# A change to a kernel

A Trainium2 kernel in raw Bass. Each change is traced through the code before it is run; then its result is given, and at the end why.

## The inputs

From the reference program:

~~~python
kernel_name = 'mk_recurrent_d1_jaxref_r4_9e49bf'
~~~

The reference program's inputs, by name, type and shape:

~~~text
L0_attn_hidden_states: float32 [4, 512, 512]
L0_attn_slope_rate: float32 [16, 1, 1]
L0_attn_w_qkv: float32 [6144, 512]
L0_attn_w_gate: float32 [2048, 512]
L0_attn_w_out: float32 [512, 2048]
L0_attn_norm_w: float32 [2048]
L0_ffn_router_weight: float32 [64, 512]
L0_ffn_router_bias: float32 [64]
L0_ffn_expert_bias: float32 [64, 512]
~~~

## The kernel

This version passes the check below. Parts that the changes do not touch are left out, as marked.

~~~python
from contextlib import ExitStack
import concourse.bass as bass
from concourse import mybir
F32 = mybir.dt.float32
F32R = mybir.dt.float32r
ALU = mybir.AluOpType
ACT = mybir.ActivationFunctionType
AX = mybir.AxisListType
NB = 4
T = 512
H = 512
NH = 16
HD = 128
NE = 64
C = 128
NPAIR = NH // 2
CYC = 2 * NPAIR
SLOTS = 28
DQW = 2 * C
# ... lines 20 to 23 left out
NXT = 4
X11, X21, X22, XT3, XT1, XT2, XT4 = range(7)
A11, A12, AS1, AS2, AS3, AS4, A22 = range(7)
PROD = {1: (A11, X11), 2: (A12, X21), 3: (AS4, X22), 4: (A22, XT4), 5: (AS1, XT1), 6: (AS2, XT2), 7: (AS3, XT3)}
GV, GQ0, GG, GQ1 = range(4)
def build(nc, x, wp, small, rw, eb, out):
    with ExitStack() as ctx:
        def sb(name, shape, dt=F32):
            return ctx.enter_context(nc.sbuf_tensor(name, shape, dt))
# ... lines 33 to 36 left out
        dxh = nc.dram_tensor("dxh", (128, 14, T), F32, kind="Internal").ap()
        dxl = nc.dram_tensor("dxl", (128, 14, T), F32, kind="Internal").ap()
        dgd = nc.dram_tensor("dgd", (NB, T, H), F32, kind="Internal").ap()
        XH = sb("XH", [128, 14, T], F32R)
        XL = sb("XL", [128, 14, T], F32R)
        WH = sb("WH", [128, 2, 7 * 256], F32R)
        WL = sb("WL", [128, 2, 7 * 256], F32R)
        STG = sb("STG", [128, 3, 1024])
        ST = sb("ST", [128, 1024])
        OH = sb("OH", [128, 1024], F32R)
        OL = sb("OL", [128, 1024], F32R)
        Y = sb("Y", [128, 2, 4, H])
        Q = sb("Q", [128, 2, T])
        K = sb("K", [128, 2, T])
        G = sb("G", [128, 2, 2, T])
        VT = sb("VT", [128, 2, 2, T])
# ... lines 53 to 59 stand in the diff
        GL = sb("GL", [128, 2, 2, T], F32R)
        SS = sb("SS", [128, 2, T])
        DQ = sb("DQ", [128, NH, DQW])
        XR = sb("XR", [128, NXT, H])
        RX = sb("RX", [128, 4, 2, NE], F32R)
        EH = sb("EH", [128, H], F32R)
        EL = sb("EL", [128, H], F32R)
        LG = sb("LG", [128, T])
        WT = sb("WT", [128, 2, T], F32R)
# ... lines 69 to 77 left out
        KE = sb("KE", [128, NH])
# ... lines 79 to 87 left out
        PT = pb("PT")
        PO = pb("PO")
        PX = pb("PX")
        prog = {e: [] for e in ("pe", "act", "dve", "pool", "sp")}
# ... lines 92 to 99 left out
        s_xb = [dsem(f"s_xb{i}") for i in range(7)]
# ... lines 101 to 108 left out
        s_v = [dsem(f"s_v{i}") for i in range(2)]
        s_k = [dsem(f"s_k{i}") for i in range(2)]
        s_sm = dsem("s_sm")
        s_rw = dsem("s_rw")
        s_eb = dsem("s_eb")
        s_out = [dsem(f"s_out{i}") for i in range(NXT)]
        def raw(e, f):
            prog[e].append(f)
        def op(e, f):
            s = done[e]
            count[s.name] += 1
            prog[e].append(lambda eng: f(eng).then_inc(s, 1))
            return s, count[s.name]
        def dma(s, f, e="sp"):
            count[s.name] += 16
            prog[e].append(lambda eng: f(eng).then_inc(s, 16))
            return s, count[s.name]
        def wait(e, *tokens):
            for t in tokens:
                if t and t[1] > waited[e].get(t[0].name, 0):
                    waited[e][t[0].name] = t[1]
                    prog[e].append(lambda eng, t=t: eng.wait_ge(t[0], t[1]))
        def f32(ap):
            return ap.bitcast(F32)
        def mm3(eng, o, ah, al, bh, bl_, first, last, skip=False):
            eng.matmul(o, ah, bh, start=first, stop=False, skip_group_check=skip)
            eng.matmul(o, ah, bl_, start=False, stop=False, skip_group_check=skip)
            return eng.matmul(o, al, bh, start=False, stop=last, skip_group_check=skip)
        def chunk(k):
# ... lines 138 to 144 stand in the diff
            a = op("dve", lambda e: e.memset(sv[:, :], 0.0))
            wait("act", a)
            tk["sv"] = op("act", lambda e: e.activation(sv[:, :], sv[:, :], ACT.Exp))
            wait("pe", tk["zero"])
            def pe(e):
                for _ in range(WARM):
# ... lines 151 to 156 left out
            tk["ident"] = op("pool", lambda e: e.affine_select(
                out=ident[:, :], in_=ident[:, :], compare_op=ALU.not_equal, fill=1.0, base=0,
                pattern=[[-1, 128]], channel_multiplier=1))
            a = op("pool", lambda e: e.memset(neg, 0.0))
            wait("pool", a)
            tk["neg"] = op("pool", lambda e: e.affine_select(
                out=neg, in_=neg, compare_op=ALU.not_equal, fill=-1.0, base=0,
                pattern=[[-1, 128]], channel_multiplier=1))
            a = op("pool", lambda e: e.iota(ixq[:, 0:C], [[-1, C]], base=0, channel_multiplier=1,
                                            allow_small_or_imprecise_dtypes=True))
            wait("pool", a)
            op("pool", lambda e: e.tensor_scalar(ixq[:, 0:C], ixq[:, 0:C], 0.0, None, ALU.min))
            op("pool", lambda e: e.iota(ixq[:, C:2 * C], [[-1, C]], base=-1, channel_multiplier=0,
                                        allow_small_or_imprecise_dtypes=True))
            op("pool", lambda e: e.memset(ones[:, :], 1.0))
            tk["ix"] = op("pool", lambda e: e.iota(ik[:, :], [[0, 1]], base=1 - C, channel_multiplier=1,
                                                   allow_small_or_imprecise_dtypes=True))
            tk["half"] = tk["ix"]
        def decays(lo, hi):
            wait("act", tk["sl"], tk["ix"])
            for h in range(lo, hi):
                a = op("act", lambda e, h=h: e.activation(DQ[:, h, :], ixq, ACT.Exp, scale=SL[:, h:h + 1]))
                tk["decay", h] = a
        def decays_masked(lo, hi):
            hs = slice(lo, hi)
            wait("pool", tk["decay", hi - 1])
            a = op("pool", lambda e: e.affine_select(
                out=DQ[:, hs, 0:C], in_=DQ[:, hs, 0:C], compare_op=ALU.is_ge, fill=0.0, base=0,
                pattern=[[0, hi - lo], [1, C]], channel_multiplier=-1))
            for h in range(lo, hi):
                tk["dq", h] = a
        def end_decays():
            tk["ke"] = op("act", lambda e: e.activation(KE[:, :], SL, ACT.Exp, scale=ik[:, 0:1]))
            wait("act", tk["sv"])
            op("act", lambda e: e.activation(sv[:, :], sv[:, :], ACT.Silu))
        def keep_warm(*tokens):
            wait("pe", *tokens)
            def pe(e):
                for _ in range(WARM):
# ... lines 196 to 200 left out
            tk["bs_free", i] = op("pe", lambda e: e.matmul(BS[i][:, :], zero[:, 0:128], zero, start=True, stop=True))
        def small_load():
            tk["sl"] = tk["nw"] = tk["rb"] = dma(s_sm, lambda e: e.dma_start(SMALL[:, :], small))
        RW = LG[:, 0:4 * NE].rearrange("p (a e) -> p a e", a=4)
        EB = SQ
        def router_loads():
# ... lines 207 to 219 stand in the diff
            k = xr_next[0] % NXT
            xr_next[0] += 1
            wait("sp", xr_free[k], *more)
            return XR[:, k, :], dma(s_x[k], lambda e: e.dma_start(XR[:, k, :], x[b, t * 128:(t + 1) * 128, :])), k
        def x_stats(h, t, tiles):
            wait("dve", tk.get("rs"))
            for i, (ap, tok, k) in enumerate(tiles):
# ... lines 227 to 232 left out
            a = op("dve", lambda e: e.tensor_scalar(ve[:, 0, :], mv[:, h, t, :, 1], LN_EPS, None, ALU.add))
# ... lines 234 to 236 left out
        def normed(h, t, i, dst, src):
            return op("dve", lambda e: e.tensor_scalar(dst, src, mv[:, h, t, i, 0:1], rs[:, h, t, i:i + 1],
                                                       ALU.subtract, ALU.mult))
        def x_norm(h, t, tiles):
            (a0, tok0, _), (a1, tok1, _) = tiles
# ... lines 242 to 244 left out
            n0 = normed(h, t, 0, a0, a0)
            wait("act", a, tok1, tk["rs", h, t])
            n1 = op("act", lambda e: e.activation(a1, a1, ACT.Identity, bias=nb[:, t:t + 1],
                                                  scale=rs[:, h, t, 1:2]))
            tk["xn", h, t] = (n0, n1)
        def first_stats(b, ts, tiles):
            u = ts[0] // 2
            made = []
            for i, t in enumerate(ts):
                wait("dve", tiles[t][1])
                made.append(op("dve", lambda e, i=i, t=t: e.bn_stats(st6[:, 2 * u + i, :], tiles[t][0])))
            for i, t in enumerate(ts):
                wait("dve", made[i])
                a = op("dve", lambda e, i=i, t=t: e.bn_aggr(mv[:, 0, t, b, :], st6[:, 2 * u + i, :]))
            wait("dve", a, tk.get(("ve_read", u)))
            s = slice(ts[0], ts[1] + 1)
            a = op("dve", lambda e: e.tensor_scalar(ve[:, u, :], mv[:, 0, s, b, 1], LN_EPS, None, ALU.add))
# ... lines 262 to 266 left out
        def first_norm0(t, tile):
            wait("dve", tk["rs", 0, t, 0])
            return normed(0, t, 0, tile[0], tile[0])
        def first_norm1(ts, tiles):
            s = slice(ts[0], ts[1] + 1)
# ... lines 272 to 275 left out
            for t in ts:
                ap, tok, k = tiles[t]
                wait("act", tok)
                tk["n1", t] = op("act", lambda e, t=t, ap=ap: e.activation(
                    ap, ap, ACT.Identity, bias=nb[:, t:t + 1], scale=rs[:, 0, t, 1:2]))
        def first_turn(tile, bank, *tokens):
# ... lines 282 to 287 left out
            if tile[2] is not None:
                xr_free[tile[2]] = d
            return d
        def first_a(t, bank, d):
            s = slice(t * 128, (t + 1) * 128)
            a = bank[:, :].rearrange("p (k n) -> p k n", k=4)
            wait("act", d)
            ha = op("act", lambda e: e.activation(XH[:, 0:4, s], a, ACT.Copy))
            tk["ca", t] = op("act", lambda e: e.activation(
                Y[:, 0, t, :].rearrange("p (k n) -> p k n", k=4), a, ACT.Copy))
            wait("dve", tk["ca", t])
            tk["xa", 0, t] = op("dve", lambda e: e.tensor_tensor(XL[:, 0:4, s], a, f32(XH[:, 0:4, s]), ALU.subtract))
        def first_blocks(t, t0, t1, bank, more, *tokens):
            wait("pe", tk["n1", t], tk["neg"], *tokens)
            a, b = t0[t][0], t1[t][0]
            def pe(e):
                for k in range(2):
                    e.transpose(bank[:, chunk(k)], b[:, chunk(2 + k)], ident[:, :])
                for o, pos, sub in ((bank[:, 256:512], b[:, 256:512], b), (more[:, 0:256], b, a)):
                    for k in range(2):
                        e.matmul(o[:, chunk(k)], pos[:, chunk(k)], ident[:, :], start=True, stop=False)
                        m = e.matmul(o[:, chunk(k)], sub[:, chunk(k)], neg, start=False, stop=True)
                return m
            tk["d1", t] = d = op("pe", pe)
            xr_free[t1[t][2]] = d
        mixes = tuple(a.rearrange("p (k n) -> p k n", k=4) for a in (
            K[:, 0, :], K[:, 1, :], V[:, 0, :, :].rearrange("p k n -> p (k n)"),
            V[:, 1, :, :].rearrange("p k n -> p (k n)")))
        def first_views(t, bank, more):
            return (slice(t * 128, (t + 1) * 128), bank[:, :].rearrange("p (k n) -> p k n", k=4),
                    more[:, 0:256].rearrange("p (k n) -> p k n", k=2), mixes[t])
        def first_mix(t, bank, more):
            s, b, m, tt = first_views(t, bank, more)
            at_ = Y[:, 0, t, :].rearrange("p (k n) -> p k n", k=4)
            wait("dve", tk["d1", t], tk["ca", t])
            a = op("dve", lambda e: e.tensor_tensor(tt[:, 0:2, :], b[:, 2:4, :], at_[:, 0:2, :], ALU.add))
            wait("dve", a)
            wait("act", a)
            a = op("dve", lambda e: e.tensor_tensor(tt[:, 2:4, :], at_[:, 2:4, :], tt[:, 0:2, :], ALU.subtract))
            tk["hb", t] = op("act", lambda e: e.activation(XH[:, 4:8, s], b, ACT.Copy))
            tk["hm", t] = op("act", lambda e: e.activation(XH[:, 8:10, s], m, ACT.Copy))
            wait("act", a)
            tk["ht", t] = op("act", lambda e: e.activation(XH[:, 10:14, s], tt, ACT.Copy))
        def first_low(t, bank, more):
            s, b, m, tt = first_views(t, bank, more)
            wait("dve", tk["hm", t])
            tk["xb0", t] = op("dve", lambda e: e.tensor_tensor(XL[:, 4:8, s], b, f32(XH[:, 4:8, s]), ALU.subtract))
            tk["xm0", t] = op("dve", lambda e: e.tensor_tensor(XL[:, 8:10, s], m, f32(XH[:, 8:10, s]), ALU.subtract))
            en = "pool" if t < 3 else "dve"
            wait(en, tk["ht", t])
            tk["xt", 0, t] = op(en, lambda e: e.tensor_tensor(XL[:, 10:14, s], tt, f32(XH[:, 10:14, s]), ALU.subtract))
        def first_tokens(xb):
            for t in range(4):
                if xb < 2:
# ... lines 342 to 352 left out
        def w_load(n, e="act"):
# ... lines 354 to 357 left out
        def w_sums(g):
            c, k = divmod(g, 4)
            n = 5 * c + k
            src = STG[:, n % 3, :]
            a11, a12, a21, a22 = (src[:, i * 256:(i + 1) * 256] for i in range(4))
            s1, s2, s3, s4 = (ST[:, i * 256:(i + 1) * 256] for i in range(4))
            wait("pool", tk["stg", n], tk.get("st_h"), tk.get("st_l"))
# ... lines 365 to 371 left out
        W_PARTS = [(0, 2, "stg", 0, 2), (2, 5, "s3", 0, 3), (5, 6, "s4", 3, 4), (6, 7, "stg", 3, 4)]
        def w_parts(g, which):
# ... lines 374 to 376 left out
            for i in which:
                b0, b1, of, s0, s1 = W_PARTS[i]
                dst = slice(b0 * 256, b1 * 256)
                src = (STG[:, n % 3, :] if of == "stg" else ST)[:, s0 * 256:s1 * 256]
                old = [tk.get(("prod", g - 2, q)) for q, (wb, _) in PROD.items() if b0 <= wb < b1]
                wait("act", tk["stg", n] if of == "stg" else tk[of, g], *old)
                a = op("act", lambda e, dst=dst, src=src: e.activation(WH[:, u, dst], src, ACT.Copy))
# ... lines 384 to 386 left out
                a = op("pool", lambda e, dst=dst, src=src: e.tensor_tensor(
                    WL[:, u, dst], src, f32(WH[:, u, dst]), ALU.subtract))
                if of != "stg":
                    tk["st_l"] = a
                for b in range(b0, b1):
# ... lines 392 to 394 left out
        def o_parts(c):
            n = 5 * c + 4
            src = STG[:, n % 3, :]
            wait("act", tk["stg", n], tk.get(("y", c - 1, 0, 3)), tk.get(("y", c - 1, 1, 3)))
            a = op("act", lambda e: e.activation(OH[:, :], src, ACT.Copy))
            wait("pool", a)
            tk["o", c] = a = op("pool", lambda e: e.tensor_tensor(OL[:, :], src, f32(OH[:, :]), ALU.subtract))
            stg_free[n % 3] = (a,)
        def product(g, q):
# ... lines 404 to 406 left out
            wb, xb = PROD[q]
# ... lines 408 to 411 left out
            if h:
                wait("pe", tk["xb", xb])
            else:
                wait("pe", *first_tokens(xb))
            if q == 1:
                wait("pe", tk.get("ba_free"))
            elif q == 5:
                wait("pe", *tk.get("bd_free", ()))
# ... lines 420 to 427 left out
            def pe(e):
                for kt in range(2):
                    w = slice(wb * 256 + kt * 128, wb * 256 + (kt + 1) * 128)
                    i = mm3(e, bank[:, :], WH[:, u, w], WL[:, u, w], XH[:, 2 * xb + kt, :], XL[:, 2 * xb + kt, :],
# ... lines 432 to 434 left out
            if h == 0 and c == NPAIR - 1 and k == 3:
                x_block(xb, d)
            if q == 1:
                wait("act", d, tk.get(("bs_free", g % 2)))
                tk["seed", g] = op("act", lambda e: e.activation(chain[:, :], BA[:, :], ACT.Copy))
# ... lines 440 to 443 left out
            elif q == 7:
                dst = place(g, 1, 1)
                wait("act", d, *place_free(g, 1, 1))
                tk["u3", g] = a = op("act", lambda e: e.activation(dst, chain[:, :], ACT.Copy))
                wait("dve", a, tk["prod", g, 5])
                tk["c22", g] = op("dve", lambda e: e.tensor_tensor(dst, dst, BD[:, :], ALU.add))
                later.append((evict, (g, 1, 1, None, tk["c22", g])))
            elif q == 3:
                dst = place(g, 0, 1)
                wait("dve", d, tk["u2", g])
                a = op("dve", lambda e: e.tensor_tensor(dst, dst, BD[:, :], ALU.add))
# ... lines 455 to 458 left out
        def keep_u2(g, chain, d):
            dst = place(g, 0, 1)
            wait("act", d, *place_free(g, 0, 1))
            tk["u2", g] = op("act", lambda e: e.activation(dst, chain[:, :], ACT.Copy))
        def q_at(c, r, b):
            return ST[:, b * T:(b + 1) * T] if c == CYC - 1 and r else Q[:, b, :]
        def k_at(c, r, b):
            return STG[:, 2, b * T:(b + 1) * T] if c == CYC - 1 and r else K[:, b, :]
# ... lines 467 to 473 left out
        def place_free(g, o, b):
            k = kind(g)
            if k == GV:
                return (tk.get(("vt_read", o, b)),)
            if k == GG:
                return (tk.get(("g_read", o, b), ()),)
            if k == GQ1 and g // 4 == CYC - 1:
                return (tk["st_h"], tk["st_l"]) if o else stg_free[2]
            return tk.get(("q_read" if o else "k_read", b), ())
        def evict(g, o, b, bank, tok):
            c, k = g // 4, kind(g)
            dst = place(g, o, b)
            func = ACT.Sigmoid if k == GG else ACT.Silu
            src = dst if bank is None else bank[:, :]
# ... lines 488 to 490 left out
            a = op("act", lambda e: e.activation(dst, src, func))
# ... lines 492 to 494 left out
                tk["g", c, o, b] = a
            else:
                tk["q" if o else "k", c, int(k == GQ1), b] = a
            return a
        def squares_turn(to, src, n):
            return op("dve", lambda e: e.transpose(to.rearrange("p (q k j) -> p q k j", q=4, k=n),
# ... lines 501 to 515 stand in the diff
            wait("pe", tk["q", c, r, b], tk["k", c, r, b], *tk.get("ps", ()))
            def pe(e):
                for k in range(4):
                    m = e.matmul(PS[:, chunk(k)], kk[:, chunk(k)], q[:, chunk(k)], start=(k == 0), stop=True,
                                 skip_group_check=True)
                return m
            d = op("pe", pe)
            tk["score", b] = d
            tk["k_read", b] = (d, tk.get(("turned", b)))
            wait("dve", d, tk["dq", h], tk.get(("p_read", b)), tk["k_move", b])
            tk["p", b] = op("dve", lambda e: e.tensor_tensor(
                P[:, b, :].rearrange("p (k m) -> p k m", k=4), PS[:, :].rearrange("p (k m) -> p k m", k=4),
                DQ[:, h, 0:C].unsqueeze(1).to_broadcast([128, 4, C]), ALU.mult))
            tk["ps"] = (tk["p", b],)
        def k_place(c, b):
            if c == CYC - 1:
                return DQ[:, 2 * b:2 * b + 2, :].rearrange("p a n -> p (a n)")[:, 0:3 * C]
            return P[:, b, 0:3 * C]
        def k_turn(c, r, b):
            wait("dve", tk["k", c, r, b], tk.get(("p_read", b)), tk.get(("k_move", b)))
            to = k_place(c, b)
# ... lines 537 to 556 stand in the diff
            for i in (1, 2):
                wait("dve", a)
                a = op("dve", lambda e, i=i: e.scalar_tensor_tensor(KV[:, i, :], KV[:, i - 1, :], past,
                                                                    PT[:, chunk(i)], ALU.mult, ALU.add))
            tk["kv"] = a
            tk["pt"] = (a,)
        def inter(c, r, b):
            h = 2 * (c % NPAIR) + r
            q = q_at(c, r, b)
            wait("pe", tk["kv"], *tk.get("po", ()))
            def pe(e):
                for k in (1, 2, 3):
                    m = e.matmul(PO[:, chunk(k)], KV[:, k - 1, :], q[:, chunk(k)], start=(k == 1), stop=False,
                                 skip_group_check=True)
                return m
            tk["inter"] = d = op("pe", pe)
            tk["q_read", b] = (d,)
            wait("dve", d)
            o = PO[:, C:4 * C].rearrange("p (k m) -> p k m", k=3)
# ... lines 576 to 585 stand in the diff
            tk["p_read", b] = d
            tk["v_read", b] = d
        def save(c, r, b):
# ... lines 589 to 598 stand in the diff
                a = op("pool", lambda e: e.tensor_copy(SS[:, b, :], SQ[:, :]))
            else:
                wait("pool", tk["ss", b])
                a = op("pool", lambda e: e.tensor_tensor(SS[:, b, :], SS[:, b, :], SQ[:, :], ALU.add))
            tk["ss", b] = tk["sq_read"] = a
        def gate(c, r, b):
            late = c == CYC - 1 and not r
            gf = G[:, r, b, :]
            o = VT[:, r, b, :] if late else PO[:, :]
            h = 2 * (c % NPAIR) + r
            wait("dve", tk["kept", r, b] if late else tk["out", c, r, b], tk["g", c, r, b], tk["nw"])
# ... lines 610 to 618 stand in the diff
            wait("dve", tk["gh", r, b])
            tk["gl", r, b] = tk["g_read", r, b] = op("dve", lambda e: e.tensor_tensor(
                GL[:, r, b, :], G[:, r, b, :], f32(GH[:, r, b, :]), ALU.subtract))
        def ypart(c, b, t, bank=None):
            bank, free = bank or (PX, tk.get("px", ()))
            wait("pe", tk["gl", 0, b], tk["gl", 1, b], tk["o", c], *free)
            def pe(e):
                s = slice(t * 128, (t + 1) * 128)
                for r in range(2):
                    o = slice(r * 512, (r + 1) * 512)
# ... lines 629 to 631 left out
            dst = Y[:, b, t, :]
            wait("dve", d)
            if c % NPAIR == 0:
                wait("dve", tk.get(("y_read", b, t)))
                a = op("dve", lambda e: e.tensor_copy(dst, bank[:, :]))
            else:
                wait("dve", tk["ya", b, t])
                a = op("dve", lambda e: e.tensor_tensor(dst, dst, bank[:, :], ALU.add))
# ... lines 640 to 642 left out
        def seed(b, t, bank, *free):
            wait("act", tk["ya", b, t], *free)
            tk["seeded", b, t] = op("act", lambda e: e.activation(bank[:, :], Y[:, b, t, :], ACT.Copy))
        def seed_after(b, t, bank, key):
            seed(b, t, bank, tk[key])
        def ypart_half(c, r, b, t, bank):
            wait("pe", tk["gl", r, b], tk["o", c], tk["seeded", b, t])
            s, o = slice(t * 128, (t + 1) * 128), slice(r * 512, (r + 1) * 512)
# ... lines 651 to 657 left out
        def ffn_logits(h, b):
            wait("pe", tk["router"], *tk.get("px", ()))
            if h:
                wait("pe", *[tk["xb", i] for i in range(7)])
# ... lines 662 to 664 left out
            def pe(e):
                for n, (kt, i) in enumerate(terms):
                    w = RX[:, kt, :, :].rearrange("p k e -> p (k e)")
                    e.matmul(PX[:, :], w, XH[:, i, :], start=(n == 0), stop=False)
                    m = e.matmul(PX[:, :], w, XL[:, i, :], start=False, stop=(n == len(terms) - 1))
                return m
            d = op("pe", pe)
            wait("act", d, tk["rb"], tk.get("lg_read"), tk["router"])
            tk["lg"] = op("act", lambda e: e.activation(LG[:, :], PX[:, :], ACT.Identity, bias=RB[:, 0:1]))
            tk["px"] = (tk["lg"],)
        def ffn_max(b):
            wait("pe", tk["lg"], *tk.get("px", ()))
# ... lines 677 to 681 left out
            src = PX[:, :].rearrange("p (t k e) -> p t k e", t=4, k=2)
            wait("dve", d)
            dve_chain(lambda e: e.tensor_copy(SC[:, :, :], src[:, :, 0, :]))
            tk["px"] = (dve_chain(lambda e: e.tensor_tensor(SC[:, :, :], SC[:, :, :], src[:, :, 1, :], ALU.add)),)
            dve_chain(lambda e: e.tensor_reduce(mx[:, :], SC[:, :, :], AX.X, ALU.max))
            tk["lx"] = op("dve", lambda e: e.tensor_tensor(
                L, SC[:, :, :], mx[:, :].unsqueeze(2).to_broadcast([128, 4, NE]), ALU.subtract))
# ... lines 689 to 691 left out
        def ffn_scores(b):
            wait("dve", tk["le"])
            dve_chain(lambda e: e.tensor_reduce(zs[:, :], L, AX.X, ALU.add))
# ... lines 695 to 703 left out
        def ffn_weights(b):
            wait("dve", tk["l"], tk.get(("sw_read", b)))
            op("dve", lambda e: e.tensor_reduce(sw[:, b, :], M8[:, :, :], AX.X, ALU.add))
            dve_chain(lambda e: e.tensor_tensor(SC[:, :, :], SC[:, :, :], L, ALU.subtract))
            wx = LG[:, :].rearrange("p (t k e) -> p t k e", t=4, k=2)
            dve_chain(lambda e: e.tensor_copy(wx[:, :, 0, :].bitcast(F32R), SC[:, :, :]))
            tk["wx"] = op("dve", lambda e: e.tensor_tensor(wx[:, :, 1, :], SC[:, :, :], wx[:, :, 0, :], ALU.subtract))
        def ffn_turn(b):
            wait("pe", tk["wx"], *tk.get("px", ()))
            def pe(e):
                for t in range(4):
                    s = slice(t * 128, (t + 1) * 128)
# ... lines 716 to 719 left out
            wait("act", d, tk.get(("wt_read", b)))
            tk["wt", b] = op("act", lambda e: e.activation(WT[:, b, :], PX[:, :], ACT.Copy))
            tk["px"] = (tk["wt", b],)
        def rms(b):
            tk["px"] = (rms_in(b, PX, 0, tk.get("px", ())),)
        def rms_in(b, bank, at_, free):
            wait("pe", tk["ss", b], *free)
# ... lines 727 to 733 left out
            src = bank[:, at_:at_ + 16].rearrange("p (t n) -> p t n", t=4)[:, :, 0]
            wait("dve", d, tk.get("rr_made"))
            a = op("dve", lambda e: e.tensor_scalar(sv[:, :], src, 1.0 / (NH * HD), RMS_EPS, ALU.mult, ALU.add))
            wait("pool", a, *[tk.get(("y_read", b, t)) for t in range(4)])
            tk["rr", b] = tk["rr_made"] = op("pool", lambda e: e.tensor_tensor(rr[:, b, :], sv[:, :], half_[:, :], ALU.pow))
            return a
        g_tiles = {}
        def g_tile_load(h, b, t):
# ... lines 742 to 753 stand in the diff
                e.matmul(PX[:, :], w, EH[:, :], start=True, stop=False)
# ... lines 755 to 765 stand in the diff
                dgd[2 * h + b, t * 128:(t + 1) * 128, :], dst), "act")
# ... lines 767 to 782 stand in the diff
            tk["y_read", b, t] = a = op("dve", lambda e: e.scalar_tensor_tensor(
                ga, bank[:, :], rr[:, b, t:t + 1], ga, ALU.mult, ALU.mult))
            wait(en, a, xtok)
            a = op(en, lambda e: e.tensor_tensor(xa, xa, ga, ALU.add))
            wait("sp", a)
            return dma(s, lambda e: e.dma_start(out[2 + b, t * 128:(t + 1) * 128, :], xa))
        U = XR[:, 2:4, :].rearrange("p a n -> p (a n)")[:, 0:7 * C].rearrange("p (k n) -> p k n", k=7)
        UH = WT[:, :, :].rearrange("p a n -> p (a n)")[:, 0:7 * C].rearrange("p (k n) -> p k n", k=7)
# ... lines 791 to 798 left out
        def unit_turn(t, kk):
            tiles = tile_of[1, t]
            wait("pe", tk["ident"], *tk["xn", 1, t], *tk.get("px", ()))
            def pe(e):
                for i, (b, kt) in enumerate(((0, kk), (0, kk + 2), (1, kk + 2), (1, kk))):
                    m = e.transpose(PX[:, chunk(i)], tiles[b][0][:, chunk(kt)], ident[:, :])
                return m
            d = op("pe", pe)
            if kk:
                for ap, tok, k in tiles:
                    xr_free[k] = d
            wait("act", d, xr_free[2], xr_free[3])
            tk["ua"] = op("act", lambda e: e.activation(
# ... lines 812 to 825 stand in the diff
            wait("act", tk["um"], tk.get("uh_free"), tk["wt_read", 0], tk["wt_read", 1])
# ... lines 827 to 843 stand in the diff
        def inserts(s):
            for f, a in at.pop(s, ()):
                f(*a)
        later = []
        def flush():
            while later:
# ... lines 850 to 863 stand in the diff
            for b, ss in (((0, (38, 40, 42, 44)), (1, (46, 48, 50, 52))) if c + 2 < CYC else
                          ((0, (38, 39, 40, 41)), (1, (42, 43, 44, 45)))):
                for t, s in enumerate(ss):
                    plan(base + s, ypart, c, b, t)
        def last_heads(c, base):
            v_steps(c, base)
            for s, f, r, b in ((10, k_turn, 0, 0), (14, k_scale, 0, 0), (14, scores, 0, 0),
# ... lines 871 to 879 left out
                plan(base + s, f, c, r, b)
            plan(base + 18, tail_load, 0, lambda: (xr_free[0],), XR[:, 0, :], XR[:, 1, :])
            plan(base + 18, tail_load, 1, lambda: (xr_free[2],), XR[:, 2, :], XR[:, 3, :])
            plan(base + 23, tail_load, 2, lambda: (*tk["q_read", 0], *tk["q_read", 1]), Q[:, 0, :], Q[:, 1, :])
            plan(base + 23, tail_load, 3, lambda: (*tk["k_read", 0], *tk["k_read", 1]), K[:, 0, :], K[:, 1, :])
            plan(base + 24, tail_load, 4, lambda: stg_free[0], STG[:, 0, 0:T], STG[:, 0, T:2 * T])
            plan(base + 22, seed_after, 0, 0, PX, ("ya", 1, 3))
            plan(base + 22, seed_after, 0, 1, BS[0], ("bs_free", 0))
            plan(base + 26, seed_after, 0, 2, BA, "ba_free")
            plan(base + 26, seed_after, 0, 3, PS, ("p", 1))
        tails = {}
        def tail_load(i, free, xa, ga):
            b, t = divmod(i, 4)
            f = free()
            wait("sp", *f)
            xt = dma(s_tx[i], lambda e: e.dma_start(xa, x[2 + b, t * 128:(t + 1) * 128, :]))
            tails[i] = (xa, xt), (ga, g_load(1, b, t, ga, s_tg[i]))
        tile_of = {}
        def load_tiles(h, t):
            tile_of[h, t] = [x_tile(2 * h + i, t) for i in range(2)]
        plan(3, w_load, 3)
# ... lines 901 to 909 stand in the diff
                    s = SLOTS * c + 7 * k + (k == 0)
                    plan(s + 2, w_sums, g + 2)
                    plan(s + 3, w_parts, g + 2, (0,))
                    plan(s + 4, w_parts, g + 2, (1,))
# ... lines 914 to 920 stand in the diff
            for b in range(2):
                base = SLOTS * ((NPAIR + 1) * h + b)
                for s, f, *a in ((27, ffn_logits, h, b), (29, ffn_max, b), (33, ffn_exp, b), (36, ffn_scores, b),
                                 (39, ffn_weights, b), (45, ffn_turn, b)):
                    plan(base + s, f, *a)
                if h == 0:
                    lo, hi = (EARLY, 10) if b == 0 else (10, NH)
                    plan(base + 33, decays, lo, hi)
# ... lines 929 to 946 stand in the diff
            xt = x_tile(b, t)
            k = xr_next[0] % NXT
            xr_next[0] += 1
# ... lines 950 to 962 stand in the diff
        t1 = [x_tile(1, t) for t in range(4)]
        for n in range(3):
            w_load(n, "sp")
        constants()
        first_stats(0, (0, 1), t0)
        first_stats(0, (2, 3), t0)
        d0 = []
        banks0 = (PS, PT, PO, PX)
# ... lines 971 to 980 left out
        first_a(1, PT, d0[1])
# ... lines 982 to 985 left out
        first_a(2, PO, d0[2])
        first_a(3, PX, d0[3])
        pairs = ((BD, BS[1]), (PS, BS[0]), (PT, PX), (PO, BS[1]))
        free = ((), (tk["xa", 0, 0],), (tk["xa", 0, 1], tk["xa", 0, 3]), (tk["xa", 0, 2],))
        for t in range(3):
            first_blocks(t, t0, t1, *pairs[t], *free[t])
# ... lines 992 to 994 left out
        first_blocks(3, t0, t1, *pairs[3], *free[3], tk["xm0", 0])
# ... lines 996 to 1002 left out
        product(0, 2)
        clear(1, tk["xm0", 3])
        w_parts(0, (2, 3))
        w_parts(1, (0,))
        w_sums(1)
        plan(2, w_parts, 1, (1,))
# ... lines 1009 to 1016 stand in the diff
                tk["g_read", o, b] = tk["d1", 3]
        for g in range(4 * CYC):
            c, k = divmod(g, 4)
            s = SLOTS * c + 7 * k
            h = c // NPAIR
            last = g + 1 == 4 * CYC
            for i, (n, q) in enumerate(((g, 6), (g, 5), (g, 2), (g, 7), (g + 1, 1), (g, 4), (g, 3))):
# ... lines 1024 to 1030 left out
        base = SLOTS * (CYC - 1)
        c = CYC - 1
        tail_load(5, lambda: stg_free[1], STG[:, 1, 0:T], STG[:, 1, T:2 * T])
        tail_load(6, lambda: (*tk["k_read", 0], *tk["k_read", 1]), STG[:, 2, 0:T], STG[:, 2, T:2 * T])
        tail_load(7, lambda: (*tk["q_read", 0], tk["p_read", 0]), ST[:, 0:T], P[:, 0, :])
        banks = (PX, BS[0], BA, PS, BS[1], BD, PO, PX)
# ... lines 1037 to 1049 left out
        rms_in(0, PT, 0, tk["pt"])
# ... lines 1051 to 1057 left out
        seed(1, 2, PO, *tk["po"])
# ... lines 1059 to 1065 left out
        rms_in(1, PT, 16, (tk["rr", 0],))
# ... lines 1067 to 1073 left out
        wait("sp", *ends)
        for i in range(NXT):
            if count[s_out[i].name]:
                wait("sp", (s_out[i], count[s_out[i].name]))
        with nc.Block() as block:
            @block.tensor
            def _(eng):
# ... lines 1081 to 1083 left out
            def _(eng):
# ... lines 1085 to 1087 left out
            def _(eng):
# ... lines 1089 to 1091 left out
            def _(eng):
# ... lines 1093 to 1095 left out
            def _(eng):
                for f in prog["sp"]:
# ... lines 1098 to 1135 left out
~~~

## The check

Each version is built for the chip and then run in the instruction-level simulator with its race detector on. The run must end, and the outputs must be finite and agree with the reference within bounds. A version can fail by a data race, a semaphore race, a deadlock, NaN or inf, wrong values, a read of memory that it has not written, or a refusal by the build. The simulator fills memory that was never written with NaN and refuses most reads of bytes that still belong to an earlier tile. The race detector takes semaphore waits and drains, with what follows from them, as order. Queue order serves between TensorE's matmuls and transposes, except in the row-tile case below; on another engine it does not order a compute instruction's write after an earlier compute instruction's read, whatever the distance. It also counts as data races, when nothing orders them, two engines on one PSUM bank and 32-partition quadrant, reads included; two matmuls from different row tiles of one tiling mode into one bank and quadrant; and two Pool instructions in which different Q7 cores both read or both write the same 16 partitions, the cores being counted from each operand's start partition. A wait on an engine's compute instruction covers its earlier compute instructions. Most reads of SBUF or PSUM bytes last written under another tensor's name are refused, padding included.

## Change 1, to the kernel above

~~~diff
--- before.py
+++ after.py
@@ -53,7 +53,8 @@
         V = sb("V", [128, 2, 4, C])
         P = sb("P", [128, 2, T])
         VB = sb("VB", [128, T])
-        KD = sb("KD", [128, 2, 3 * C])
+        KN = sb("KN", [128, 3 * C])
+        KD = sb("KD", [128, 3 * C])
         KV = sb("KV", [128, 3, C])
         SQ = sb("SQ", [128, T])
         GH = sb("GH", [128, 2, 2, T], F32R)
@@ -138,7 +139,7 @@
             return slice(k * C, (k + 1) * C)
         zero = P[:, 1, :]
         ixq = DQ[:, NH - 1, :]
-        neg = KD[:, 0, 0:128]
+        neg = KD[:, 0:128]
         tk = {}
         def constants():
             tk["zero"] = op("dve", lambda e: e.memset(zero, 0.0))
@@ -207,13 +208,12 @@
             tk["rw"] = dma(s_rw, lambda e: e.dma_start(RW, rw))
             for k in range(2):
                 tk["eb"] = dma(s_eb, lambda e, k=k: e.dma_start(EB[k * NE:(k + 1) * NE, :], eb))
-        def router_parts():
+        def router_parts(k):
+            src, parts = ((RW, (RX[:, :, 0, :], RX[:, :, 1, :])), (EB[:, :], (EH[:, :], EL[:, :])))[k]
             wait("dve", tk["rw"], tk["eb"])
-            op("dve", lambda e: e.tensor_copy(RX[:, :, 0, :], RW))
-            a = op("dve", lambda e: e.tensor_copy(EH[:, :], EB[:, :]))
+            a = op("dve", lambda e: e.tensor_copy(parts[0], src))
             wait("dve", a)
-            op("dve", lambda e: e.tensor_tensor(RX[:, :, 1, :], RW, f32(RX[:, :, 0, :]), ALU.subtract))
-            tk["router"] = op("dve", lambda e: e.tensor_tensor(EL[:, :], EB[:, :], f32(EH[:, :]), ALU.subtract))
+            tk["router"] = op("dve", lambda e: e.tensor_tensor(parts[1], src, f32(parts[0]), ALU.subtract))
         xr_free = [None] * NXT
         xr_next = [0]
         def x_tile(b, t, *more):
@@ -501,15 +501,21 @@
                                                    src.rearrange("p (k i q) -> p q k i", k=n, q=4)))
         def squares_move(s, to, src):
             for a in range(4):
-                p = slice(32 * a, 32 * (a + 1))
-                d = dma(s, lambda e, p=p: e.dma_start(to[:, :, p], src[p, :]))
+                d = dma(s, lambda e, a=a: e.dma_start(to(a), src[32 * a:32 * (a + 1), :]))
             return d
+        def v_at(c, r, b):
+            if c == CYC - 1 and r:
+                return DQ[:, 4 + 2 * b:6 + 2 * b, :].rearrange("p a (k n) -> p (a k) n", n=C)
+            return V[:, b, :, :]
         def v_turn(c, r, b):
             wait("dve", tk["vt", c, r, b], tk.get("vb_free"))
             tk["vt_read", r, b] = tk["v_turned"] = squares_turn(VB[:, :], VT[:, r, b, :], 4)
         def v_move(c, r, b):
-            wait("sp", tk["v_turned"], tk.get(("v_read", b)), *tk.pop(("v_first", b), ()))
-            tk["vb_free"] = tk["v", c, r, b] = squares_move(s_v[b], V[:, b, :, :], VB)
+            wait("sp", tk["v_turned"], *tk.pop(("v_first", b), ()))
+            if c < CYC - 1 or not r:
+                wait("sp", tk.get(("v_read", b)))
+            to = v_at(c, r, b)
+            tk["vb_free"] = tk["v", c, r, b] = squares_move(s_v[b], lambda a: to[:, :, 32 * a:32 * (a + 1)], VB)
         def scores(c, r, b):
             h = 2 * (c % NPAIR) + r
             q, kk = q_at(c, r, b), k_at(c, r, b)
@@ -537,20 +543,24 @@
             d = squares_turn(to, k_at(c, r, b)[:, 0:3 * C], 3)
             tk["turned", b] = d
             tk["k_read", b] = (d, tk.get(("score", b)))
-            wait("sp", d, tk["state", b])
-            tk["k_move", b] = squares_move(s_k[b], KD[:, b, :].rearrange("p (k n) -> p k n", k=3), to)
+            wait("sp", d, tk.get("kd"))
+            tk["k_move", b] = squares_move(s_k[b], lambda a: KN[:, 3 * 32 * a:3 * 32 * (a + 1)].rearrange(
+                "p (k n) -> p k n", k=3), to.rearrange("p (q n) -> p q n", q=4))
         def k_scale(c, r, b):
             h = 2 * (c % NPAIR) + r
-            wait("act", tk["k_move", b], tk["ke"])
-            tk["kd", b] = op("act", lambda e: e.activation(KD[:, b, :], KD[:, b, :], ACT.Copy, scale=KE[:, h:h + 1]))
+            wait("act", tk["k_move", b], tk["ke"], tk["state"])
+            tk["kd"] = op("act", lambda e: e.activation(
+                KD[:, :].rearrange("t (k a j) -> t k a j", k=3, a=4),
+                KN[:, :].rearrange("t (a k j) -> t k a j", a=4, k=3), ACT.Copy, scale=KE[:, h:h + 1]))
         def states(c, r, b):
             h = 2 * (c % NPAIR) + r
-            wait("pe", tk["kd", b], tk["v", c, r, b], *tk["pt"])
+            v = v_at(c, r, b)
+            wait("pe", tk["kd"], tk["v", c, r, b], *tk["pt"])
             def pe(e):
                 for i in range(3):
-                    m = e.matmul(PT[:, chunk(i)], KD[:, b, chunk(i)], V[:, b, i, :], start=True, stop=True)
+                    m = e.matmul(PT[:, chunk(i)], KD[:, chunk(i)], v[:, i, :], start=True, stop=True)
                 return m
-            tk["state", b] = s = op("pe", pe)
+            tk["state"] = s = op("pe", pe)
             past = DQ[:, h, 2 * C - 1:2 * C]
             wait("dve", s, tk.get("inter"), tk["dq", h])
             a = op("dve", lambda e: e.tensor_copy(KV[:, 0, :], PT[:, chunk(0)]))
@@ -576,10 +586,11 @@
             tk["scaled"] = op("dve", lambda e: e.tensor_tensor(
                 o, o, DQ[:, h, C:2 * C].unsqueeze(1).to_broadcast([128, 3, C]), ALU.mult))
         def intra(c, r, b):
+            v = v_at(c, r, b)
             wait("pe", tk["scaled"], tk["p", b], tk["v", c, r, b])
             def pe(e):
                 for k in range(4):
-                    m = e.matmul(PO[:, chunk(k)], V[:, b, k, :], P[:, b, chunk(k)], start=False, stop=True,
+                    m = e.matmul(PO[:, chunk(k)], v[:, k, :], P[:, b, chunk(k)], start=False, stop=True,
                                  skip_group_check=True)
                 return m
             tk["out", c, r, b] = d = op("pe", pe)
@@ -589,10 +600,10 @@
             wait("act", tk["out", c, r, b], tk["vt_read", r, b])
             tk["kept", r, b] = op("act", lambda e: e.activation(VT[:, r, b, :], PO[:, :], ACT.Copy))
             squares(c, r, b)
-        def squares(c, r, b):
+        def squares(c, r, b, *gated):
             wait("act", tk["out", c, r, b], tk.get("sq_read"))
             q = op("act", lambda e: e.activation(SQ[:, :], PO[:, :], ACT.Square))
-            tk["po"] = (q,)
+            tk["po"] = (q, *gated)
             wait("pool", q)
             if c % NPAIR == 0 and r == 0:
                 wait("pool", tk.get(("rms", b)))
@@ -610,9 +621,9 @@
             tk["gf", r, b] = op("dve", lambda e: e.scalar_tensor_tensor(gf, o, NW[:, h:h + 1], gf,
                                                                         ALU.mult, ALU.mult))
         def gate_high(c, r, b):
+            if c + 1 < CYC or r:
+                squares(c, r, b, tk["gf", r, b])
             wait("act", tk["gf", r, b])
-            if c + 1 < CYC or r:
-                squares(c, r, b)
             wait("act", tk.get(("y", c - 1, b, 3)))
             tk["gh", r, b] = op("act", lambda e: e.activation(GH[:, r, b, :], G[:, r, b, :], ACT.Copy))
         def gate_low(c, r, b):
@@ -742,12 +753,15 @@
             tile = x_tile(2 * h + b, t)
             g_tiles[h, b, t] = tile, xr_next[0] % NXT
             xr_next[0] += 1
+        g_norm, g_mixed = {}, {}
         def g_make(h, b, t):
             (ap, tok, k), kg = g_tiles.pop((h, b, t))
             dst = XR[:, kg, :]
             wait("dve", tok, xr_free[kg])
-            n = normed(h, t, b, dst, ap)
-            xr_free[k] = n
+            xr_free[k] = g_norm[h, b, t] = normed(h, t, b, dst, ap)
+            g_tiles[h, b, t] = dst, kg
+        def g_mix(h, b, t):
+            dst = g_tiles[h, b, t][0]
             wait("pe", tk["wt", b], *tk.get("px", ()))
             w = WT[:, b, t * 128:(t + 1) * 128]
             def pe(e):
@@ -755,11 +769,13 @@
                 return e.matmul(PX[:, :], w, EL[:, :], start=False, stop=True)
             d = op("pe", pe)
             tk["wt_read", b] = d
-            wait("dve", d, n)
+            wait("dve", d, g_norm[h, b, t])
             a = op("dve", lambda e: e.scalar_tensor_tensor(dst, dst, sw[:, b, t:t + 1], PX[:, :], ALU.mult, ALU.add))
             tk["px"] = (a,)
-            tk["sw_read", b] = a
-            wait("act", a)
+            tk["sw_read", b] = g_mixed[h, b, t] = a
+        def g_silu(h, b, t):
+            dst, kg = g_tiles.pop((h, b, t))
+            wait("act", g_mixed.pop((h, b, t)))
             a = op("act", lambda e: e.activation(dst, dst, ACT.Silu))
             wait("act", a)
             xr_free[kg] = tk["gd", h, b, t] = dma(s_gs[kg], lambda e: e.dma_start(
@@ -767,16 +783,14 @@
         def g_load(h, b, t, ap, s, *free):
             wait("sp", tk["gd", h, b, t], *free)
             return dma(s, lambda e: e.dma_start(ap, dgd[2 * h + b, t * 128:(t + 1) * 128, :]))
-        def final(h, b, t, xt, gt, s):
+        def final(b, t, xt, gt):
             (xa, xtok), (ga, gtok) = xt, gt
             wait("dve", gtok, tk["rr", b], tk["ya", b, t])
             a = op("dve", lambda e: e.scalar_tensor_tensor(ga, Y[:, b, t, :], rr[:, b, t:t + 1], ga,
                                                            ALU.mult, ALU.mult))
             tk["y_read", b, t] = a
             wait("pool", a, xtok)
-            a = op("pool", lambda e: e.tensor_tensor(xa, xa, ga, ALU.add))
-            wait("sp", a)
-            return a, dma(s, lambda e: e.dma_start(out[2 * h + b, t * 128:(t + 1) * 128, :], xa))
+            return op("pool", lambda e: e.tensor_tensor(xa, xa, ga, ALU.add))
         def final_last(b, t, bank, xt, gt, s, en):
             (xa, xtok), (ga, gtok) = xt, gt
             wait("dve", gtok, tk["rr", b], tk["yl", b, t])
@@ -812,14 +826,14 @@
                 U[:, 0:4, :], PX[:, :].rearrange("p (k n) -> p k n", k=4), ACT.Copy))
             tk["px"] = (tk["ua"],)
         def unit_sub(o, x_, y_):
-            return op("dve", lambda e: e.tensor_tensor(U[:, o, :], x_, y_, ALU.subtract))
+            return op("pool", lambda e: e.tensor_tensor(U[:, o, :], x_, y_, ALU.subtract))
         def unit_mix(t, kk):
-            wait("dve", tk["ua"])
+            wait("pool", tk["ua"])
             a = unit_sub(XT1, U[:, XT3, :], U[:, X11, :])
-            wait("dve", a)
+            wait("pool", a)
             tk["um"] = unit_sub(XT2, U[:, X22, :], U[:, XT1, :])
         def unit_more(t, kk):
-            wait("dve", tk["um"])
+            wait("pool", tk["um"])
             unit_sub(XT3, U[:, XT2, :], U[:, X11, :])
             tk["um"] = unit_sub(XT4, U[:, X21, :], U[:, XT2, :])
         def unit_high(t, kk):
@@ -827,17 +841,18 @@
             tk["uh"] = op("act", lambda e: e.activation(UH, U, ACT.Copy))
         def unit_low(t, kk):
             wait("dve", tk["uh"])
-            a = op("dve", lambda e: e.tensor_tensor(U.bitcast(F32R), U, f32(UH), ALU.subtract))
+            tk["ul"] = op("dve", lambda e: e.tensor_tensor(U.bitcast(F32R), U, f32(UH), ALU.subtract))
+        def unit_store(t, kk):
             s = slice(t * 128, (t + 1) * 128)
-            wait("sp", tk["uh"], a)
+            wait("sp", tk["uh"], tk["ul"])
             dma(s_us, lambda e: e.dma_start(dxh[:, kk::2, s], f32(UH)))
             d = dma(s_us, lambda e: e.dma_start(dxl[:, kk::2, s], U))
             xr_free[2] = xr_free[3] = tk["uh_free"] = tk["us"] = d
         def x_block(i, free):
             s = slice(2 * i, 2 * i + 2)
-            wait("sp", tk["us"], free)
-            dma(s_xb[i], lambda e: e.dma_start(f32(XH[:, s, :]), dxh[:, s, :]))
-            tk["xb", i] = dma(s_xb[i], lambda e: e.dma_start(f32(XL[:, s, :]), dxl[:, s, :]))
+            wait("act", tk["us"], free)
+            dma(s_xb[i], lambda e: e.dma_start(f32(XH[:, s, :]), dxh[:, s, :]), "act")
+            tk["xb", i] = dma(s_xb[i], lambda e: e.dma_start(f32(XL[:, s, :]), dxl[:, s, :]), "act")
         at = {}
         def plan(s, f, *a):
             at.setdefault(s, []).append((f, a))
@@ -850,14 +865,14 @@
                 f, a = later.pop(0)
                 f(*a)
         def v_steps(c, base):
-            o = int(c < CYC - 1)
-            for s, r, b in ((6, 0, 0), (10, 0, 1), (19 + o, 1, 0), (23 + o, 1, 1)):
+            for s, r, b in ((6, 0, 0), (10, 0, 1), *(((20, 1, 0), (24, 1, 1)) if c < CYC - 1 else
+                                                     ((12, 1, 0), (14, 1, 1)))):
                 plan(base + s, v_turn, c, r, b)
                 plan(base + s + 1, v_move, c, r, b)
         def heads_of(c, base):
             steps = (k_turn, k_scale, scores, states, inter, intra, gate, gate_high, gate_low)
             for r, s in ((0, base + 7), (1, base + 21)):
-                for b, o in ((0, (3, 7, 7, 9, 11, 13, 13, 14, 15)), (1, (8, 12, 11, 13, 15, 17, 17, 18, 19))):
+                for b, o in ((0, (3, 8, 9, 9, 11, 13, 13, 14, 15)), (1, (8, 12, 13, 13, 15, 17, 17, 18, 19))):
                     for f, k in zip(steps, o):
                         plan(s + k, f, c, r, b)
             v_steps(c, base)
@@ -901,9 +916,9 @@
         plan(6, w_load, 4)
         for c in range(CYC):
             b0 = SLOTS * c
-            plan(b0 + (27 if c + 1 < CYC else 18), o_parts, c)
+            plan(b0 + (25 if c + 1 < CYC else 18), o_parts, c)
             if c + 1 < CYC:
-                plan(b0 + 30, w_load, 5 * c + 7)
+                plan(b0 + 28, w_load, 5 * c + 7)
             for k in range(4):
                 g = 4 * c + k
                 if g + 2 < 4 * CYC:
@@ -914,7 +929,7 @@
                     plan(s + 7 - (k == 0), w_parts, g + 2, (2, 3))
                     n = 5 * ((g + 2) // 4) + (g + 2) % 4 + 3
                     if n < 5 * CYC:
-                        plan(s + 10 - (k == 0), w_load, n)
+                        plan(SLOTS * c + (13, 19, 33, 36)[k], w_load, n)
         for c in range(CYC):
             (heads_of if c + 1 < CYC else last_heads)(c, SLOTS * c)
         for h in range(2):
@@ -929,18 +944,21 @@
                     plan(base + 36, decays_masked, lo, hi)
                 base += 2 * SLOTS
                 for t, s in enumerate((27, 29, 32, 35)):
-                    plan(base + s - 5, g_tile_load, h, b, t)
+                    plan(base + s - (5 if t < 2 else 4), g_tile_load, h, b, t)
                     plan(base + s, g_make, h, b, t)
+                    plan(base + s + 1, g_mix, h, b, t)
+                    plan(base + s + 2, g_silu, h, b, t)
         plan(2, router_loads)
-        plan(12, router_parts)
-        for t, (load, stats, norm, s0, s1) in enumerate(((119, 122, 125, 129, 143), (144, 147, 149, 153, 161),
-                                                         (162, 168, 169, 171, 179), (180, 182, 184, 187, 199))):
+        plan(17, router_parts, 0)
+        plan(22, router_parts, 1)
+        for t, (load, stats, norm, s0, s1) in enumerate(((119, 122, 125, 129, 139), (141, 144, 146, 149, 159),
+                                                         (161, 164, 166, 169, 179), (181, 184, 186, 189, 199))):
             plan(load, x_second, t)
             plan(stats, x_second_stats, t)
             plan(norm, x_second_norm, t)
             for kk, s in enumerate((s0, s1)):
                 at.setdefault(s, []).insert(0, (unit_turn, (t, kk)))
-                for i, f in ((1, unit_mix), (2, unit_more), (4, unit_high), (5, unit_low)):
+                for i, f in ((1, unit_mix), (2, unit_more), (4, unit_high), (5, unit_low), (6, unit_store)):
                     plan(s + i, f, t, kk)
         fin = {}
         def final_load(b, t):
@@ -950,13 +968,18 @@
             fin[b, t] = (*xt, XR[:, k, :], g_load(0, b, t, XR[:, k, :], s_gl[k], xr_free[k]), k)
         def final_first(b, t):
             xa, xtok, k, ga, gtok, kg = fin[b, t]
-            xr_free[kg], xr_free[k] = final(0, b, t, (xa, xtok), (ga, gtok), s_out[k])
+            xr_free[kg] = final(b, t, (xa, xtok), (ga, gtok))
+        def final_store(b, t):
+            xa, _, k, _, _, kg = fin[b, t]
+            wait("sp", xr_free[kg])
+            xr_free[k] = dma(s_out[k], lambda e: e.dma_start(out[b, t * 128:(t + 1) * 128, :], xa))
         base = SLOTS * NPAIR
         plan(base + 11, rms, 0)
         plan(base + 15, rms, 1)
         for i, (b, t) in enumerate((b, t) for b in range(2) for t in range(4)):
-            plan(base + 13 + 3 * i, final_load, b, t)
-            plan(base + 17 + 3 * i, final_first, b, t)
+            plan(base + (13 if i < 2 else 15) + 3 * i, final_load, b, t)
+            plan(base + 18 + 3 * i, final_first, b, t)
+            plan(base + 20 + 3 * i, final_store, b, t)
         t0 = [(G[:, t // 2, t % 2, :], dma(s_xs[t], lambda e, t=t: e.dma_start(
             G[:, t // 2, t % 2, :], x[0, t * 128:(t + 1) * 128, :])), None) for t in range(4)]
         small_load()
@@ -1009,8 +1032,8 @@
         at[3].insert(0, (w_parts, (1, (2, 3))))
         tk["bd_free"], tk["ps"], tk["pt"], tk["po"], tk["px"] = (
             (tk["xb0", 0],), (tk["xb0", 1],), (tk["xb0", 2],), (tk["xb0", 3],), (tk["xm0", 2],))
+        tk["state"] = tk["d1", 3]
         for b in range(2):
-            tk["state", b] = tk["d1", 3]
             tk["k_read", b] = (tk["xt", 0, b],)
             tk["v_first", b] = (tk["xt", 0, 2 + b],)
             for o in range(2):
~~~

### Trace

1. The diff in order.
- Buffers: KD shrinks from [128,2,384] to [128,384] and KN [128,384] is added; the total is unchanged. `neg` becomes `KD[:, 0:128]`.
- `router_parts(k)` is split in two, at slots 17 and 22 instead of 12.
- `squares_move` takes a function `to(a)`. `v_at` puts the last cycle's r=1 V in DQ heads 4 to 7.
- `k_turn`/`k_scale`/`states` stage through KN and use one KD.
- `squares` gains `*gated`, and `gate_high` calls it before its wait on gf.
- `g_make` is split into make, mix and silu; `final` into first and store.
- The unit subtracts move to Pool; `unit_low` is split from `unit_store`; `x_block` DMAs move to the act queue.
- Slots change for v, heads, o_parts, w_load, unit and final steps. `tk["state"]` is set once.

2. KN/KD chain. `k_turn` writes `to`, then sp waits `d, tk.get("kd")` and DMAs four pieces into KN. The first trip has no "kd", and KN is fresh. `k_scale` waits `tk["k_move", b], tk["ke"], tk["state"]`, reads KN and writes KD. At the first trip "state" is `tk["d1", 3]`, the last reader of `neg`. `neg` was written by Pool and read by PE after `tk["neg"]`, so the KD write is ordered after it.

3. Slots for one cycle, r=0: k_turn b0 at base+10, k_scale b0 at 15, states b0 at 16; k_turn b1 at 15, k_scale b1 at 19, states b1 at 20. Does k_turn b1 at 15 precede k_scale b0 at 15 in program order? If so, its KN move would wait on the older "kd" and overwrite KN before k_scale b0 reads it. The order within a slot is plan order: `heads_of` loops b=0 first, so k_scale(b0) is appended to at[15] before k_turn(b1). k_turn(b1) then sees kd from b0. That closes.

4. r=1: s=base+21. k_turn b0 at 24, k_scale b0 at 29, states b0 at 30; k_turn b1 at 29, k_scale b1 at 33, states at 34. r=0 b1 k_scale at 19 precedes k_turn at 24. The next cycle's k_turn at base+28+10=38 comes after 33. In slot 29 b0 again comes first.

5. KN layout. `to` has form p(q k j) with q=4: partition i, then q, k, j. Source piece a is partitions 32a..32a+31, whose rows hold [q, (k j)], 96 wide per q. The destination is KN[:, 96a:96a+96] as [128, 3, 32], while the source is [32, 4, 96]. Both have 128*96 = 12288 elements, but the shapes differ: 3-D [128,3,32] against [32,4,96]. The old form had `to[:, :, p]`, shape [128,3,32], against src[p,:], shape [32,384]. That already differed and ran, so the DMA compares element counts. Element order: the source goes partition i (32), q (4), (k j) (96); the destination goes partition t=4i+q, k, j. Row t thus receives source i=t//4, q=t%4. The old rearrangement used the same flattening, src[32, 384] into [128,3,32].

6. The new source form `to.rearrange("p (q n) -> p q n", q=4)` has n=96 for 384 columns. Each row's 96 elements are contiguous on both sides, so the data agrees with the old mapping. KN column a*96+k*32+j equals old KD column k*128+32a+j. `k_scale` writes KD viewed "t (k a j)" as "t k a j" and reads KN "t (a k j)" as "t k a j". Indices match.

7. The v move calls `src[32*a:...]` on VB, which is a tensor handle as before. `to[:, :, 32a:32(a+1)]` on V gives [128,4,32], as before. In `squares_move` the lambda binds `a=a` and `to(a)` runs in the call; in `v_move`, `to` is local. These are sound.

8. `v_at` with c=15, r=1: DQ[:, 4+2b:6+2b, :] is [128,2,256], rearranged "p a (k n) -> p (a k) n" with n=128 to [128,4,128]. a and k are mergeable. Who still reads DQ heads 4 to 7? Cycle 15 uses h=14 and 15. Cycle 10 (c%8=2, h=4,5) and cycle 11 (h=6,7) are the last users. `k_place` at cycle 15 uses DQ heads 0 to 3. So heads 4-7 last matter at cycle 11: `scores` (DVE reads 0:C), `scaled` (DVE) and `past` (DVE).

9. Is the DMA into DQ[4:8] ordered after those reads? `v_move` waits `tk["v_turned"]`, a DVE instruction of cycle 15, and the check says a wait on an engine's compute instruction covers its earlier compute instructions. All DQ readers are on DVE. The masking write by Pool precedes `tk["dq"]`, which DVE waited. That closes it. Pieces b=0 and b=1 are disjoint.

10. Readers: `states` and `intra` wait `tk["v", c, r, b]`. VB itself is guarded by `vb_free`. In cycle 15, v_turn(1,0) is at base+12, v_move at 13, v_turn(1,1) at 14. v_turn(0,1) is at 10 and v_move at 11. Each turn waits the preceding `vb_free`. VT r=1 of cycle 15 must be evicted by base+12: r=1's V is product group 4c with o=1, written before cycle c's heads; `tk["vt",...,1,b]` existence at 12 depends on evictions. Group 60 has kind GV, and o=0/1 outputs both come from product group 4c (with later evicts). The exact o/r relation is in left-out lines, but b0 and b1 for r=0 are used at 6 and 10, while slot 12 lies after group end. The key would exist.

11. Semaphore s_v[b]: moves r=0 then r=1 on the same semaphore. Previously `v_move` r=1 waited `v_read`, which implied that waiters on the first count had passed. Now r=1 b=0 (slot 13) is issued after v_turned(1,0), whose v_turn waited `vb_free` = v(0,1), on s_v[1] only. Has s_v[0]'s r=0 DMA completed? v_turn(0,1) at slot 10 waited vb_free = v(0,0), s_v[0]'s full count, so DVE observed it. The r=1 increments follow. s_v[1]: v_turn(1,0) waited v(0,1) before. So the first DMA's completion precedes the later increments, and PE's wait on the earlier value can be met only by the earlier increments. That closes it.

12. s_k[b]: each k_move b follows after `kd`, so the earlier move was waited by act. k_move b1 followed by scores' wait `tk["k_move", b]`: in `heads_of`, k_move(b0) again at r=1 follows kd(b1,r0), which waited later moves. Count sound.

13. `scores` waits `p_read` and `k_move`: P is overwritten after the K staging is moved. scores b0 at slot 16 and k_scale at 15. In `scores` for b1, slot 20. `tk["k_move", b]` exists. The k_turn write into P waits p_read b: intra b0 at 18, k_turn r=1 b0 at 24, later. In the last cycle the listed lines are partly omitted.
In last_heads, k_turn at 10, k_scale at 14: k_scale of cycle 14's r=1 b1 is at base14+33 = base15+5, earlier than 10. The rest of its order is left out; KN safety there cannot be checked from print.

14. PS/PO order: `gate_high` calls squares before waiting gf, with `tk["po"] = (q, gf)`. PO must not be read by ACT while DVE gate reads it. The old code had act wait `tk["gf"]` before the Square, giving bank exclusion. Now `squares` waits only `tk["out"]` and `sq_read`; gate, on DVE, reads `o = PO[:, :]` unless late, and waits `tk["out"]`, g and nw. ACT's Square of PO and DVE's scalar_tensor_tensor of PO are both ordered only after the PE matmul.

15. Could another act wait order them? The wait in `squares` is (out, sq_read), where sq_read is Pool's previous SS add, which precedes this gate. The statements between gate (slot 13) and gate_high (14) might make ACT wait on a later DVE token, such as product evictions or w_parts. At r=0 b=0, gate is at base+20 and gate_high at 21. For c=0 nothing printed in these slots makes act wait on a DVE operation after this gate in every trip; k_scale at base+19 waits state only. The PSUM page of the Trainium skill states that two engines on one bank and quadrant at once collide, reads included. The check counts this as a race.

16. Does `*gated` help? It only delays the next PE writer of PO. It does not order the two readers. DVE's gate has no wait on the Square either, since it is issued in an earlier slot.

17. Remaining moves. Unit subtracts on Pool act on SBUF U; `ua` and `um` waits are present. U's first rewrite waits xr_free. `unit_low` reads U on DVE after act's `uh`, which waited `um`. `x_block` on act waits us and free. `g_make` to `g_silu` keep their tokens. `final_first` sets xr_free[kg] while xr_free[k] is set two slots later; a new x_tile of slot k comes two loads on, at +6 against store at +7 from load. For i=0: load at 13, store at 20, while i=2 loads at 21. That closes.

18. The riskiest access is the unordered pair of PO reads in `gate` and `gate_high`, present in nearly every head, starting in cycle 0. Since both start from the same `tk["out"]`, overlap is likely. The forecast is a PSUM bank race reported by the detector.

Verdict before the run: it fails with a data race (chance of passing: 7 in 100).

### Result

The version failed with a data race.

~~~text
PsumBankConflict: PSUM bank conflict (core 0): DVE READ(PO) and the earlier Activation READ(PO) both use PSUM bank 6, partitions 0-31, and nothing orders them: the earlier instruction is Activation instruction #79 and engine DVE is only synchronized with Activation instructions through #69.
Prior Instruction I-5694 : ACT Activation wait:S[s_pe]>=38 out=[dt.float32@SQ_set:[[512, 128], [1, 512]]] in=[dt.float32@PO_set:[[512, 128], [1, 512]], 0, 1, 0] func=ActivationFunctionType.Square  update:S[s_act]++1
Current Instruction I-7797 : DVE TensorScalarPtr wait:S[s_sm]>=16 out=[dt.float32@G_set:[[2048, 128], [1, 512]]] in=[dt.float32@PO_set:[[512, 128], [1, 512]], dt.float32@SMALL_set+16:[[33, 128], [1, 1]], dt.float32@G_set:[[2048, 128], [1, 512]]] op0=AluOpType.mult reverse0=False op1=AluOpType.mult reverse1=False apply_transpose=False is_tensor_scalar_addr=False is_scalar_tensor_tensor=True is_tensor_tensor_scan=False negate_second_output=False  update:S[s_dve]++1
~~~

## Why change 1 failed

Another version passed the same check. Against the failing version (the hunks that bear on the fault; one other is left out):

~~~diff
--- before.py
+++ after.py
@@ -600,10 +605,10 @@
             wait("act", tk["out", c, r, b], tk["vt_read", r, b])
             tk["kept", r, b] = op("act", lambda e: e.activation(VT[:, r, b, :], PO[:, :], ACT.Copy))
             squares(c, r, b)
-        def squares(c, r, b, *gated):
+        def squares(c, r, b):
             wait("act", tk["out", c, r, b], tk.get("sq_read"))
             q = op("act", lambda e: e.activation(SQ[:, :], PO[:, :], ACT.Square))
-            tk["po"] = (q, *gated)
+            tk["po"] = (q,)
             wait("pool", q)
             if c % NPAIR == 0 and r == 0:
                 wait("pool", tk.get(("rms", b)))
@@ -621,9 +626,9 @@
             tk["gf", r, b] = op("dve", lambda e: e.scalar_tensor_tensor(gf, o, NW[:, h:h + 1], gf,
                                                                         ALU.mult, ALU.mult))
         def gate_high(c, r, b):
+            wait("act", tk["gf", r, b])
             if c + 1 < CYC or r:
-                squares(c, r, b, tk["gf", r, b])
-            wait("act", tk["gf", r, b])
+                squares(c, r, b)
             wait("act", tk.get(("y", c - 1, b, 3)))
             tk["gh", r, b] = op("act", lambda e: e.activation(GH[:, r, b, :], G[:, r, b, :], ACT.Copy))
         def gate_low(c, r, b):
@@ -950,7 +955,7 @@
                     plan(base + s + 2, g_silu, h, b, t)
         plan(2, router_loads)
         plan(17, router_parts, 0)
-        plan(22, router_parts, 1)
+        plan(8, router_parts, 1)
         for t, (load, stats, norm, s0, s1) in enumerate(((119, 122, 125, 129, 139), (141, 144, 146, 149, 159),
                                                          (161, 164, 166, 169, 179), (181, 184, 186, 189, 199))):
             plan(load, x_second, t)
~~~

The message names an ACT `Square` reading `PO` and a later DVE `TensorScalarPtr` reading `PO`, which is the `scalar_tensor_tensor` in `gate`. It is likely the first one, since its printed wait is `S[s_sm]>=16`.

The change put `squares(c, r, b, tk["gf", r, b])` in front of `wait("act", tk["gf", r, b])`. The Square then waits only for `tk["out", c, r, b]` and `sq_read`. `gate` waits for the same matmul, `g` and `nw`. Neither reader waits for the other, and DVE is synchronized with ACT only through #69 while the Square is #79.

`tk["po"] = (q, *gated)` makes the next TensorE writer wait for both readers but does not order them. The deciding rule stands in the stated check and in the Trainium skill's PSUM page: two engines on one bank and quadrant conflict, reads included.

The repair waits for `gf` before `squares`. The Square then follows `gate`, and `(q,)` alone covers both readers. This cures the fault.

A chip could be harmed too. The same page measures ScalarE read against VectorE read as raising `PSUM_COLLISION`, status 1004, with mostly wrong data. Whether these two overlap on a chip is not run.

The trace in hindsight. The forecast was right; steps 14 to 16 decided it. The result settles that no unseen ACT wait ordered this pair.

False: step 13, "intra b0 at 18": it is 7+13=20. Step 15, "waits state only": `k_scale` also waits `k_move` and `ke`. Step 17, "at +6 against store at +7": for i=0 the load is 13, the store 20 and the i=2 load 21, so +8 against +7, and i=1 is the same; from i=2 on they are +6 against +5. Step 9, "All DQ readers are on DVE": Pool's `affine_select` in `decays_masked` also reads `DQ[:, hs, 0:C]`, but DVE waits for it through `tk["dq", h]`, so the conclusion stands.

Steps 10 and 13 leaned on left-out lines.

Missed: `EB = SQ`, and `router_parts(1)` at slot 22 follows the first `squares` at 7+14=21, which overwrites `SQ`. That fault is not run; the passing version moves the read to slot 8.

To carry over. When a wait is moved past a PSUM read, check that the other engine's read of the same bank is still ordered against it; a token handed only to the next writer does not order two readers. When a read of an aliased buffer is postponed, compare its slot with the first write under the other name.
